# A change to a kernel

A Trainium2 kernel in raw Bass. Each change is traced through the code before it is run; then its result is given, and at the end why.

## The inputs

From the reference program:

~~~python
kernel_name = 'mk_gnn_preln_d1_gnn_r8_646952'
_drawn_inputs = setup_inputs
def setup_inputs(seed: int=0):
    np.random.seed(seed)
    _w = jnp.asarray
    def _rec_inputs():
        import jax
        import jax.numpy as jnp
        _gk = jax.random.key(seed)
        x = -0.000202 + 1 * jax.random.normal(jax.random.fold_in(_gk, 1), (12500, 64), jnp.float32)
        src = jax.random.randint(jax.random.fold_in(_gk, 2), (200000,), 0, 12500, jnp.int32)
        dst = jax.random.randint(jax.random.fold_in(_gk, 3), (200000,), 0, 12500, jnp.int32)
        _o = jnp.argsort(dst, stable=True)
        src = src[_o]
        dst = dst[_o]
        edge_attr_64 = -8.16379e-05 + 0.999858 * jax.random.normal(jax.random.fold_in(_gk, 12), (200000, 64), jnp.float32)
        return (x, src, dst, edge_attr_64)
    x, src, dst, edge_attr_64 = _rec_inputs()
    def _L0_gnn_setup():
        import jax, jax.numpy as jnp
        import numpy as np
        N_NODES = 12500
        N_EDGES = 200000
        IN_SIZE = 64
        OUT_SIZE = 64
        N_HEADS = 2
        NEG_SLOPE = 0.2
        BN_EPS = 1e-05
        key = jax.random.key(seed)
        ks = jax.random.split(key, 8)
        atom = jax.random.normal(ks[0], (N_NODES, IN_SIZE), dtype=jnp.float32)
        bond = jax.random.normal(ks[1], (N_EDGES, IN_SIZE), dtype=jnp.float32)
        W = jax.random.normal(ks[2], (IN_SIZE, OUT_SIZE * N_HEADS), dtype=jnp.float32) * 0.1
        attn_l = jax.random.normal(ks[3], (N_HEADS, OUT_SIZE), dtype=jnp.float32) * 0.1
        attn_r = jax.random.normal(ks[4], (N_HEADS, OUT_SIZE), dtype=jnp.float32) * 0.1
        bn_gamma = jnp.ones((OUT_SIZE,), dtype=jnp.float32)
        bn_beta = jnp.zeros((OUT_SIZE,), dtype=jnp.float32)
        src = jax.random.randint(ks[5], (N_EDGES,), 0, N_NODES, dtype=jnp.int32)
        dst = jax.random.randint(ks[6], (N_EDGES,), 0, N_NODES, dtype=jnp.int32)
        return {'atom': atom, 'bond': bond, 'W': W, 'attn_l': attn_l, 'attn_r': attn_r, 'bn_gamma': bn_gamma, 'bn_beta': bn_beta, 'src': src, 'dst': dst}
    _L0_gnn_all = _L0_gnn_setup()
    _L0_gnn_in = {k: v for k, v in _L0_gnn_all.items() if k in ('W', 'attn_l', 'attn_r', 'bn_gamma', 'bn_beta')}
    del _L0_gnn_all
    return {'x': x, 'src': src, 'dst': dst, 'edge_attr_64': edge_attr_64, 'L0_gnn_W': _L0_gnn_in['W'], 'L0_gnn_attn_l': _L0_gnn_in['attn_l'], 'L0_gnn_attn_r': _L0_gnn_in['attn_r'], 'L0_gnn_bn_gamma': _L0_gnn_in['bn_gamma'], 'L0_gnn_bn_beta': _L0_gnn_in['bn_beta']}
def setup_inputs(seed=0):
    import zlib
    import numpy as np
    out = dict(_drawn_inputs(seed))
    spreads = {'L0_gnn_bn_gamma': (1.0, 0.2), 'L0_gnn_bn_beta': (0.0, 0.1)}
    factors = {}
    for name, (base, spread) in spreads.items():
        noise = np.random.default_rng([zlib.crc32(name.encode()), seed]).standard_normal(out[name].shape)
        drawn = base * np.exp(spread * noise) if base else spread * noise
        out[name] = jnp.asarray(drawn.astype(out[name].dtype))
    for name, factor in factors.items():
        out[name] = (out[name] * factor).astype(out[name].dtype)
    return out
~~~

## The kernel

This version passes the check below. Parts that the changes do not touch are left out, as marked.

~~~python
import concourse.bass as bass
from concourse import mybir
from contextlib import ExitStack
N, E, F, H = 12500, 200000, 64, 2
P = 128
EPP = 2
GROUP = P * EPP
WIN = 32
CG = 16
CT = CG * EPP
NQ = 4
GQ, TQ = CG // NQ, CT // NQ
# ... lines 13 to 18 left out
NGP = NCH * CG
RP = 112
RG = NGP // RP
assert RP * RG == NGP
# ... lines 23 to 29 left out
EPAD = NGP * GROUP
# ... lines 31 to 36 left out
BIG = 1.0e37
NEG_SLOPE, LN_EPS, BN_EPS = 0.2, 1e-5, 1e-5
# ... lines 39 to 65 left out
def cols_upto(c):
    return sum(len(col_tiles(i)) for i in range(c + 1))
def col_batches_upto(c):
    n = cols_upto(c) * P // COL_BATCH
    return n - n // COL_ROUND, n // COL_ROUND
def row_tiles(c):
    if c < ROW_FIRST:
        return []
    if c == NCH - 1:
        return [(0, NGR - 1 - c * CG)]
    m = c - ROW_FIRST
    return [(EPP - 1, CG - 1)] if (m + 1) * ROW_SHARE // ROW_SPAN > m * ROW_SHARE // ROW_SPAN else []
ROW_CHUNKS = [c for c in range(NCH) if row_tiles(c)]
def rows_of_tile(c, j, g):
    return min(P, E - (c * CG + g) * GROUP - j * P)
def rows_due(n):
    return sum(rows_of_tile(c, *row_tiles(c)[0]) for c in ROW_CHUNKS[n % ROW_BUFS:n + 1:ROW_BUFS])
ZIN = NZ - 1
def z_upto(c):
    return max(0, min(c - LAG + 1 + 2 * (c == NCH - 1), ZIN))
def gnn_kernel(nc, x, src, dst, ea, w_l, gb_l, src_l, src_q, src_c, dst_l, dst_pad, dst_n, dst_r, base_l, base_q, base_o, ea_t, out):
    f32, i32, u8 = mybir.dt.float32, mybir.dt.int32, mybir.dt.uint8
    ALU, ACT, AX = mybir.AluOpType, mybir.ActivationFunctionType, mybir.AxisListType
    def view(ap, dims, off=0):
        return bass.AP(ap.tensor, ap.offset + off, [list(ap.ap[0])] + [list(d) for d in dims])
    with ExitStack() as ctx:
        def sb(name, shape, dt=f32):
            return ctx.enter_context(nc.sbuf_tensor(name, shape, dt))
        def sem(name):
            return ctx.enter_context(nc.semaphore(name))
        h_tab = nc.dram_tensor("h_tab", (N, FH), f32, kind="Internal").ap()
        er_tab = nc.dram_tensor("er_tab", ((EW_ROWS + WIN) * H,), f32, kind="Internal").ap()
        hT_tab = nc.dram_tensor("hT_tab", (F, N), f32, kind="Internal").ap()
        state_tab = nc.dram_tensor("state_tab", (N, SROW), f32, kind="Internal").ap()
        acc = sb("acc", [P, H, NACC])
        accf = acc[:, :, :].rearrange("p h n -> p (h n)")
        GS, ES, BS = CT * FH, CT * F1, CG // 2 * GROUP
        XR = GS + ES + BS
        work = sb("work", [P, XR + NZ * NR * F])
        assert XR <= NZ * NR * F and (NCH - 1) % 2 == 0 and EPP * NH == N
        gat = [view(work[:, :], [[CG * FH, EPP], [FH, CG], [1, FH]], i * XR) for i in range(2)]
        edge = [view(work[:, :], [[CG * F1, EPP], [F1, CG], [1, F1]], i * XR + GS) for i in range(2)]
        bt = [view(work[:, :], [[GROUP, CG // 2], [1, GROUP]], i * XR + GS + ES) for i in range(2)]
        xres = view(work[:, :], [[NR * F, NZ], [1, NR * F]], XR)
        zT = view(accf, [[NP_, NZ], [1, NP_]])
        Z_IN = NZ - 5
        HALF = F // H
        CP = P - HALF
        hT_cols = view(acc[CP:P, 0, :], [[NACC, H], [1, N]])
        onehot = sb("onehot", [P, CT, WIN])
        scaled = sb("scaled", [P, CT, H, WIN])
        ohT_i = sb("ohT_i", [P, NB4, GROUP], i32)
        ohT = ohT_i[:, :, :].bitcast(f32)
        srcI = sb("srcI", [P, NCH, EPP, CG], i32)
        rel_i = sb("rel_i", [P, NCH, EPP, CG], i32)
        rel = rel_i[:, :, :, :].bitcast(f32)
        er_run = sb("er_run", [P, NOG, WIN, H])
        er_idx = sb("er_idx", [P, NOG], i32)
        er_all = sb("er_all", [P, NOG * OWC])
        er_st = sb("er_st", [P, NB4, H, CG])
        own = sb("own", [P, NB4, CG])
        elh = sb("elh", [P, 2, EPP, H, CG])
        offs = sb("offs", [P, P], i32)
        coffs, coffs_t, coffs_u = (sb(n, [P, EPP * P], i32) for n in ("coffs", "coffs_t", "coffs_u"))
        row_tile = sb("row_tile", [P, ROW_BUFS, FH])
        cols = sb("cols", [P, COL_BUFS, H, P])
        col_w = sb("col_w", [P, H, H, CG])
        raw_mv = sb("raw_mv", [P, 2, EPP, CG])
        ident = sb("ident", [P, P])
        ones = sb("ones", [P, P])
        iota_i = sb("iota_i", [P, WIN], i32)
        part_i = sb("part_i", [P, 1], i32)
        part = sb("part", [P, 1])
        zero1 = sb("zero1", [P, 1])
        wlr = sb("wlr", [P, 2 * H])
        wlr2 = sb("wlr2", [P, EPP * 2 * H])
        wpair = sb("wpair", [P, CG // 2, H, CG])
        wb = sb("wb", [P, H, F])
        flag = sb("flag", [P, 1], i32)[BP:BP + 1]
        flag_n = sb("flag_n", [P, 2])[BP:BP + 1]
# ... lines 146 to 165 stand in the diff
        carry = sb("carry", [R2, 2, R2])
        cin, cout = (carry[0:1, i, :].rearrange("p (h g) -> p h g", h=H) for i in range(2))
        cc = sb("cc", [R2, 2, R2])
        fmax = sb("fmax", [1, H, 1])
        fdif = sb("fdif", [1, H])
        fexp = sb("fexp", [1, H])
        rden = sb("rden", [P, NR, H])
        zw = sb("zw", [P, NR, H, F])
        zn = sb("zn", [P, 2, NR, F])
        stats = sb("stats", [P, NZ * BN6 + 3])
        raw_stats = sb("raw_stats", [P, 2])
        pre = stats[:, PRE * BN6:PRE * BN6 + 3]
        fold = sb("fold", [P, 2, P])
        eps1 = sb("eps1", [P, 1])
        col = sb("col", [P, 9])
        BOTH, MU, AVG, DEV, VAR, STD, SCALE, SHIFT = (slice(a, b) for a, b in ((0, 2), (2, 3), (3, 4), (4, 5), (5, 6), (6, 7),
                                                                              (7, 8), (8, 9)))
        xln = view(accf, [[F, NB], [1, F]])
        tln = view(accf, [[F, NB], [1, F]], NB * F)
        GW = GROUP + 1
        hrow = view(accf, [[FH, NB], [1, FH]], 2 * NB * F)
        o = 2 * NB * F + NB * FH
        drw_i = view(accf, [[GW, RG], [1, GW]], o).bitcast(i32)
        taken = [o + RG * GW]
        def lend(*dims):
            size = 1
            for d in dims:
                size *= d
            taken[0] += size
            assert taken[0] <= H * NACC
            step_, ap = size, []
            for d in dims:
                step_ //= d
                ap.append([step_, d])
            return view(accf, ap, taken[0] - size)
        zrow = lend((EW_ROWS + WIN - N) * H)[0:1]
        wall, wtmp = lend(3, H * F), lend(H * F)
        Wd, alb, arb = (wall[:, i, :] for i in range(3))
        wB = lend(H, P)[0:F]
        odd = view(accf, [[GROUP, RG], [1, GROUP]], NB * F)[0:RP]
        assert RG * GROUP <= NB * F
        odd_n, wide = lend(2), lend(RG)
        ln_a, ln_b, er = lend(NB), lend(NB), lend(NB, H)
        g_mean, g_var = raw_mv[:, 0], raw_mv[:, 1]
        base_b, base_4 = lend(NGP).bitcast(i32), lend(NCH, NB4).bitcast(i32)
        prod = view(scaled[:, :, :, :], [[CG * F, EPP], [F, CG], [1, F]])
        due = lend(3, NCH - LAG)[BP:BP + 1]
        due_all = lend(NCH - LAG).bitcast(i32)
        due_i = due_all[BP:BP + 1]
        CLEAR = [(taken[0], H * NACC), (0, NB * F), (NB * F, 2 * NB * F), (2 * NB * F, taken[0])]
        given = [0]
        def piece(*dims):
            size = 1
            for d in dims:
                size *= d
            given[0] += size
            assert given[0] <= XR
            step_, ap = size, []
            for d in dims:
                step_ //= d
                ap.append([step_, d])
            return view(work[:, :], ap, given[0] - size)[0:GT]
        g_src, g_dst, g_to, g_row_i = (piece(n).bitcast(i32) for n in (1, 1, 1, GT))
        g_row, g_same, g_apart, g_below, g_tmp = (piece(GT) for _ in range(5))
        g_dstf, g_dup, g_h, g_ea, g_er = piece(1), piece(1), piece(FH), piece(F), piece(H)
        g_e, g_prod, g_s, g_diag, g_sb = piece(F1), piece(F), piece(H), piece(H, GT), piece(H, GT)
        g_mx, g_dif, g_ex, g_u = piece(H), piece(2 * H), piece(2 * H), piece(H, F1)
        g_old, g_new, g_init = piece(SROW), piece(SROW), piece(SROW)
        pt = [ctx.enter_context(nc.psum_tensor(f"pt{i}", [P, 512], f32)) for i in range(2)]
        p_s = ctx.enter_context(nc.psum_tensor("p_s", [P, 512], f32))
        p_m = ctx.enter_context(nc.psum_tensor("p_m", [P, 512], f32))
        p_r = ctx.enter_context(nc.psum_tensor("p_r", [P, 512], f32))
        p_q = ctx.enter_context(nc.psum_tensor("p_q", [P, 512], f32))
        po = [ctx.enter_context(nc.psum_tensor(f"po{i}", [P, 512], f32)) for i in range(2)]
        sT_ps = p_s[0:R2, 0:GROUP]
        p_e = p_m[:, 0:H * CT].rearrange("p (h j g) -> p h j g", h=H, j=EPP)
        fb_ps = p_m[0:F1, 64:64 + H]
        tgt = p_m[:, 128:128 + NCH * NB4]
        iota = p_m[:, 512 - WIN:512]
        sL = p_r[0:R2, 0:GROUP]
        drow = p_r[0:R2, 0:GROUP + 2]
        mx_ps = p_r[0:R2, GROUP:2 * GROUP]
# ... lines 248 to 318 left out
        scores_ok = sem("scores_ok")
# ... lines 320 to 425 left out
        def _(sp):
# ... lines 427 to 443 left out
            sp.dma_start(base_b, bass.AP(base_l.tensor, 0, [[0, P], [1, NGP]])).then_inc(base_in, 16)
# ... lines 445 to 524 left out
        def _(pool):
# ... lines 526 to 590 left out
            for q in range(NOG):
                n = min(P, NGP - q * P)
# ... lines 593 to 625 left out
        def _(act):
# ... lines 627 to 695 left out
            def load_cols(c):
                b0 = COL_ROUND * (c - COL_FIRST + 2)
                for cc, j, r0 in col_batches[b0:b0 + COL_BATCHES[0]]:
                    n = cols_upto(cc - 1) + j
                    if n >= COL_BUFS:
                        act.wait_ge(cols_read, n - COL_BUFS + 1)
                    for i, r in enumerate(col_regs(cc, j * P + r0, j * P + r0 + COL_BATCH, ENG.Activation), r0):
# ... lines 703 to 759 left out
        def _(pe):
# ... lines 761 to 819 left out
            def bond_scores(c):
                if c:
                    pe.wait_ge(scores_ok, c)
                for i in range(CG // 2):
                    m = mm(sT_ps, wpair[:, i, :, :].rearrange("p h g -> p (h g)"), bt[c % 2][:, i, :],
                           start=(i == 0), stop=False, skip_group_check=True)
                m.then_inc(bond_scored, 1)
            def col_scores(c):
                for j, g in col_tiles(c):
                    for i in range(H):
                        m = mm(sT_ps[:, j * P:(j + 1) * P], col_w[0:HALF, i, :, :].rearrange("p h g -> p (h g)"),
# ... lines 831 to 833 left out
            def own_turn():
                pe.wait_ge(own_in, 16 * NOG)
                for q in range(NOG):
                    n, cs = min(P, NGP - q * P), min(OC, NCH - q * OC)
# ... lines 838 to 843 left out
            def near_scores(c):
                pe.wait_ge(near_ok, c + 1)
                for b in range(NB4):
                    m = mm(sT_ps, er_st[:, b, :, :].rearrange("p h g -> p (h g)"), ohT[:, b, :], start=False, stop=False,
                           skip_group_check=True)
                m.then_inc(er_added, 1)
            def far_scores(c):
                pe.wait_ge(elh_ok, NQ * (c + 1))
                for j in range(EPP):
                    m = mm(sT_ps[:, j * P:(j + 1) * P], elh[:, c % 2, j, :, :].rearrange("p h g -> p (h g)"), ident[:, :],
# ... lines 854 to 870 left out
            def chunk(c):
# ... lines 872 to 890 left out
                for j in range(EPP):
                    m = nc.tensor.transpose(p_e[:, :, j, :], pT[:, j * P:(j + 1) * P], ident[0:R2, 0:R2])
# ... lines 893 to 970 left out
        def _(dve):
            v = nc.vector
            done = [v_steps, 0]
            def step(ins):
                done[1] += 1
                ins.then_inc(done[0], 1)
                dve.wait_ge(done[0], done[1])
            def also(ins):
                done[1] += 1
                ins.then_inc(done[0], 1)
# ... lines 981 to 990 left out
            step(v.memset(ends[:, :, :], 0.0))
            step(v.memset(carry[:, :, :], 0.0))
# ... lines 993 to 997 left out
            step(v.memset(tail_in[:, :, 0:1], -BIG))
            step(v.memset(head_in[:, :, CG:CG + 1], -BIG))
# ... lines 1000 to 1013 left out
            def make_e(c, k):
# ... lines 1015 to 1024 left out
                for rows_h, js, g0, g1 in rows_of(c, k):
                    added = v.tensor_tensor(edge[q][:, js, g0:g1, 0:F], rows_h[:, :, :, 0:F],
                                            turned[:, js, g0 - GQ * k:g1 - GQ * k, :], ALU.add)
# ... lines 1028 to 1035 left out
            def centred(c):
# ... lines 1037 to 1039 left out
                step(v.tensor_reduce(g_mean, h, AX.X, ALU.add))
# ... lines 1041 to 1043 left out
            def normalised(c):
                h = gat[c][:, :, :, 0:F]
                dve.wait_ge(raw_squared, c + 1)
                step(v.tensor_reduce(g_var, prod, AX.X, ALU.add))
                step(v.tensor_scalar(g_var, g_var, 1.0 / F, LN_EPS, ALU.mult, ALU.add))
# ... lines 1049 to 1052 left out
            def scored(c):
                h = gat[c][:, :, :, 0:F]
                for hd in range(H):
                    step(v.tensor_tensor(prod, h, view(wb_ps[:, hd * F:(hd + 1) * F], [[0, EPP], [0, CG], [1, F]]),
                                         ALU.mult))
                    step(v.tensor_reduce(gat[c][:, :, :, F + hd], prod, AX.X, ALU.add))
            def centre(i):
                b0, b1 = QS[i]
                dve.wait_ge(x_in[i], 32)
                step(v.tensor_reduce(ln_a[0:NP_, b0:b1], xln[0:NP_, b0:b1], AX.X, ALU.add))
# ... lines 1063 to 1066 left out
            def variance(i):
                b0, b1 = QS[i]
                dve.wait_ge(ln_squared, i + 1)
                step(v.tensor_reduce(ln_a[0:NP_, b0:b1], xln[0:NP_, b0:b1], AX.X, ALU.add))
                step(v.tensor_scalar(ln_a[0:NP_, b0:b1], ln_a[0:NP_, b0:b1], 1.0 / F, LN_EPS, ALU.mult, ALU.add))
# ... lines 1072 to 1082 left out
            for i, ab in enumerate((alb, arb)):
                step(v.tensor_tensor(wtmp[:, :], Wd[:, :], ab[:, :], ALU.mult))
                step(v.tensor_reduce(wlr[:, i * H:(i + 1) * H], wtmp[:, :].rearrange("p (h d) -> p h d", h=H), AX.X, ALU.add))
# ... lines 1086 to 1112 left out
            for a in range(CG // NB4):
                w = slice(a * WIN, (a + 1) * WIN)
                step(v.tensor_scalar(tgt[w], base_4[w].rearrange("p c b -> p (c b)"), part[w], float(-a * WIN),
                                     ALU.add, ALU.add))
            dve.wait_ge(drw_in, 16)
            step(v.tensor_tensor(odd, drw_i[0:RP, :, 1:GW], drw_i[0:RP, :, 0:GROUP], ALU.is_lt))
            step(v.tensor_reduce(odd_n[0:RP, 0:1], odd, AX.XY, ALU.add))
            step(v.tensor_tensor(wide[0:RP], drw_i[0:RP, :, GROUP - 1], drw_i[0:RP, :, 0], ALU.subtract))
            step(v.tensor_scalar(wide[0:RP], wide[0:RP], float(WIN), None, ALU.is_ge))
            step(v.tensor_reduce(odd_n[0:RP, 1:2], wide[0:RP], AX.X, ALU.add))
            step(v.tensor_tensor(odd_n[0:RP, 0:1], odd_n[0:RP, 0:1], odd_n[0:RP, 1:2], ALU.add))
# ... lines 1124 to 1135 left out
            def penalties(c):
                dve.wait_ge(drow_in, 16 * (c + 1))
                step(v.tensor_copy(drow, drow_i[:, :]))
                v.tensor_tensor(pen[:, :], drow_i[:, 1:GROUP + 2], drow[:, 0:GROUP + 1], ALU.not_equal).then_inc(drow_free, 1)
                own = drow[:, 1:GROUP + 1]
                also(v.tensor_scalar(pen_first[:, :], own, drow[:, 1:2], -BIG, ALU.not_equal, ALU.mult))
                also(v.tensor_scalar(pen_last[:, :], own, drow[:, GROUP:GROUP + 1], -BIG, ALU.not_equal, ALU.mult))
                also(v.tensor_scalar(ends[:, LINKF, 0:1], drow[:, GROUP:GROUP + 1], drow[:, 0:1], -BIG,
                                     ALU.not_equal, ALU.mult))
                step(v.tensor_scalar(ends[:, LINKB, 0:1], drow[:, 1:2], drow[:, GROUP + 1:GROUP + 2], -BIG,
                                     ALU.not_equal, ALU.mult))
                dve.wait_ge(drow_free, c + 1)
                step(v.tensor_scalar(pen[:, :], pen[:, :], -BIG, None, ALU.mult))
                step(v.tensor_copy(view(ends[:, CONNF, :], [[(CONNB - CONNF) * R2, 2], [1, 1]]), view(pen[:, :], [[GROUP, 2], [1, 1]])))
# ... lines 1150 to 1152 left out
            def make_near(c):
                dve.wait_ge(near_in, 16 * (c + 1))
                also(v.tensor_tensor(ohT, ohT_i[:, :, :], view(tgt[:, c * NB4:(c + 1) * NB4], [[1, NB4], [0, GROUP]]),
# ... lines 1156 to 1174 left out
            penalties(0)
            centred(1)
            normalised(1)
            dve.wait_ge(own_turned, 1)
            whole = NCH // OC
            step(v.tensor_copy(er_all[:, 0:whole * OWC], po[0][:, 0:whole * OWC]))
            step(v.tensor_copy(view(er_all[:, :], [[OC * NB4, H], [1, NCH % OC * NB4]], whole * OWC),
                               view(po[0][:, :], [[OC * NB4, H], [1, NCH % OC * NB4]], whole * OWC)))
            make_near(0)
            scored(1)
            for k in range(NQ):
                make_e(1, k)
            dve.wait_ge(ident_ok, 1)
            step(v.tensor_tensor(fold[:, 0, :].rearrange("p (r f) -> p r f", r=NR), view(ident[:, :], [[0, NR], [1, F]]),
                                 view(ident[:, :], [[0, NR], [1, F]], F), ALU.add))
            step(v.tensor_scalar(fold[:, 0, :], fold[:, 0, :], 1.0 / NR, None, ALU.mult))
            step(v.tensor_tensor(fold[:, 1, :], ident[:, :], fold[:, 0, :], ALU.subtract))
            node, t, u = (a[0:NCH, :] for a in (coffs, coffs_t, coffs_u))
            dve.wait_ge(coffs_in, 16)
            step(v.tensor_scalar(t, node, 1311.0, None, ALU.mult))
            step(v.tensor_scalar(t, t, 17, None, ALU.logical_shift_right))
            step(v.scalar_tensor_tensor(node, t, -float(NB), node, ALU.mult, ALU.add))
            step(v.tensor_scalar(u, node, 0.0, None, ALU.is_lt))
            step(v.tensor_tensor(t, t, u, ALU.subtract))
            step(v.scalar_tensor_tensor(node, u, float(NB), node, ALU.mult, ALU.add))
            step(v.tensor_scalar(u, node, 1, None, ALU.bitwise_and))
            step(v.tensor_scalar(node, node, 1, None, ALU.logical_shift_right))
            step(v.scalar_tensor_tensor(t, node, float(NP_), t, ALU.mult, ALU.add))
            step(v.scalar_tensor_tensor(node, u, float(NH), t, ALU.mult, ALU.add))
            signal(coffs_ok)
            def z_block(b, made, read, turned):
                z = z_bank(b)[0:NP_, :]
                n, zb = zw[0:NP_], zn[0:NP_, b % 2]
                dve.wait_ge(made, b + 1)
                step(v.tensor_scalar(rden[0:NP_], view(z, [[H * F1, NR], [F1, H]], F), 1e-30, float(H), ALU.max, ALU.mult))
                step(v.reciprocal(rden[0:NP_], rden[0:NP_]))
                step(v.tensor_tensor(n, view(z, [[H * F1, NR], [F1, H], [1, F]]),
                                     view(rden[0:NP_, 0, :], [[H, NR], [1, H], [0, F]]), ALU.mult))
                if b >= 2:
                    dve.wait_ge(turned, b - 1)
                v.tensor_tensor(zb, n[:, :, 0, :], n[:, :, 1, :], ALU.add).then_inc(read, 1)
            def z_stat(b, kept):
                dve.wait_ge(kept, b + 1)
                at = b * BN6 + (3 if b >= PRE else 0)
                also(v.bn_stats(stats[:, at:at + BN6], zT[:, b, :]))
            def z_stat_halves(b):
                dve.wait_ge(zT_ok, b + 1)
                at = b * BN6 + (3 if b >= PRE else 0)
                for r in range(NR):
                    also(v.bn_stats(stats[r * F:(r + 1) * F, at:at + BN6], acc[0:F, r, b * NP_:(b + 1) * NP_]))
            def pre_stats():
                dve.wait_ge(done[0], done[1])
                step(v.bn_aggr(raw_stats[:, :], stats[:, 0:PRE * BN6]))
                also(v.tensor_copy(pre[:, 1:2], raw_stats[:, 0:1]))
                also(v.tensor_scalar(pre[:, 2:3], raw_stats[:, 1:2], float(PRE * NP_), None, ALU.mult))
            last_base = []
            def load_cols(c, i):
                if c == COL_FIRST - 2:
                    dve.wait_ge(cols_table_in, 32)
                b0 = COL_ROUND * (c - COL_FIRST + 2) + COL_BATCHES[0] + i
                for cc, j, r0 in col_batches[b0:b0 + 1]:
                    n = cols_upto(cc - 1) + j
                    if n >= COL_BUFS:
                        dve.wait_ge(cols_read, n - COL_BUFS + 1)
                    for i, r in enumerate(col_regs(cc, j * P + r0, j * P + r0 + COL_BATCH, ENG.DVE), r0):
                        copied = v.tensor_copy(view(cols[0:HALF, n % COL_BUFS, 0, i:i + 1], [[P, H]]),
                                               view(acc[CP:P, 0, bass.ds(r, 1)], [[NACC, H]]))
                    copied.then_inc(cols_dve_ok, 1)
            def chunk(c):
                last = c == NCH - 1
                if last:
                    base = last_base
                    z_block(NZ - 4, z_made, z_ok, zT_made)
                    make_e(c, NQ - 2)
                    make_e(c, NQ - 1)
                else:
                    if c >= RAW:
                        make_e(c, NQ - 1)
                    for b in z_seen(c):
                        z_block(b, z_made, z_ok, zT_made)
# ... lines 1255 to 1268 stand in the diff
                for hd in range(H):
                    also(v.tensor_tensor_scan(tail_in[:, hd, 1:CG + 1], rw(LINKF, hd), rw(TAILC, hd),
                                              tail_in[:, hd, 0:1], ALU.add, ALU.max))
                    (step if hd else also)(v.tensor_tensor_scan(view(head_in[:, hd, :], [[-1, CG]], CG - 1),
                                              view(rw(LINKB, hd), [[-1, CG]], CG - 1),
                                              view(rw(HEADC, hd), [[-1, CG]], CG - 1), -BIG, ALU.add, ALU.max))
                also(v.tensor_tensor(cin, tail_in[:, :, 0:CG],
                                     rows[0:1, CONNF, :].rearrange("p (h g) -> p h g", h=H), ALU.add))
                step(v.tensor_tensor(cout, head_in[:, :, 1:CG + 1],
                                     rows[0:1, CONNB, :].rearrange("p (h g) -> p h g", h=H), ALU.add))
                step(v.tensor_tensor(fmax[:, :, :], cin[:, :, 0:1], head_in[:, :, 0:1], ALU.max))
# ... lines 1280 to 1287 stand in the diff
                    z_block(NZ - 3, z_made, z_ok, zT_made)
                else:
                    also(v.tensor_copy(tail_in[:, :, 0:1], tail_in[:, :, CG:CG + 1]))
                    base += base_regs(c, 4, 8)
                if RAW <= c + 1 < NCH:
                    make_e(c + 1, 0)
                if last:
                    z_stat(NZ - 5, zT_ok)
                dve.wait_ge(p_turned, c + 1)
                if c:
                    dve.wait_ge(sums_made, 2 * c)
                if last:
                    for g0, g1 in sums_of(c):
                        for j in range(EPP):
                            t0, n = j * CG + g0, g1 - g0
                            part_ok = v.tensor_tensor(scaled[:, t0:t0 + n, :, :], view(onehot[:, t0:t0 + n, :], [[WIN, n], [0, H], [1, WIN]]),
                                                      view(p_m[:, t0:t0 + 1], [[1, n], [CT, H], [0, WIN]]), ALU.mult)
                        part_ok.then_inc(scaled_ok, 1)
                    z_stat(NZ - 4, zT_ok)
                    z_stat(NZ - 3, zT_ok)
                else:
                    v.tensor_tensor(scaled[:, :, :, :], view(onehot[:, :, :], [[WIN, CT], [0, H], [1, WIN]]),
                                    view(p_m[:, 0:H * CT], [[1, CT], [CT, H], [0, WIN]]), ALU.mult).then_inc(scaled_ok, 1)
                    base += base_regs(c, 8, CG)
                if c + 1 < NCH:
                    make_near(c + 1)
                if c == NCH - 2:
                    dve.wait_ge(scaled_ok, c + 1)
                    make_onehot(c + 1)
                    z_block(NZ - 5, z_made, z_ok, zT_made)
                for b in z_seen(c) if not last else []:
                    z_stat_halves(b)
                if RAW <= c + 1 < NCH - 1:
                    make_e(c + 1, 1)
                if c + 1 < NCH:
                    penalties(c + 1)
                if c == 0:
                    dve.wait_ge(acc_zeroed, len(CLEAR))
                dve.wait_ge(open_all, c + 1)
                at = acc[0:F1, :, bass.ds(base[0], 1)]
                if c:
                    dve.wait_ge(sums_added, 2 * c)
                also(v.tensor_tensor(at, at, fb_ps.unsqueeze(2), ALU.mult))
                for i, (g0, g1) in enumerate(sums_of(c)):
                    dve.wait_ge(sums_made, 2 * c + i + 1)
                    for g in range(g0, g1):
                        at = acc[0:F1, :, bass.ds(base[g], WIN)]
                        bank, w0 = sum_home(c, g)
                        added = v.tensor_tensor(at, at, bank[0:F1, w0:w0 + H * WIN].rearrange("p (h w) -> p h w", h=H),
                                                ALU.add)
                        if i and g == g0:
                            added.wait_op(sums_added, 2 * c + i, "sem-ge")
                        else:
                            added.wait_op(done[0], done[1], "sem-ge")
                        if g + 1 < g1:
                            also(added)
                        else:
                            added.then_inc(sums_added, 1)
                    if i < COL_BATCHES[1] and COL_FIRST - 2 <= c < NCH - 2:
                        load_cols(c, i)
                    if g1 == 8 and RAW <= c + 1 < NCH:
                        make_e(c + 1, 2 if c + 1 < NCH - 1 else 1)
            def closing():
                last_base[:] = base_regs(NCH - 1, 0, CG)
                pre_stats()
                chunk(NCH - 2)
                chunk(NCH - 1)
                z_block(NZ - 2, z_made, z_ok, zT_made)
                z_block(NZ - 1, z_made, z_ok, zT_made)
                z_stat(NZ - 2, zT_ok)
                dve.wait_ge(zT_made, NZ)
                v.bn_stats(stats[:, (NZ - 1) * BN6 + 3:NZ * BN6 + 3], z_turned(NZ - 1)).then_inc(last_read, 1)
            for i in range(2):
                dve.wait_ge(hT_out[i], 32 * len(HT[i::4]))
            for c in range(NCH - 2):
                chunk(c)
            reached = done[1]
            with if_flag(dve, ENG.DVE):
                closing()
                def run(_):
                    dve.drain()
                run(v.memset(g_init[:, 0:H], -BIG))
# ... lines 1370 to 1372 left out
                with dve.Fori(0, E // GT) as i:
# ... lines 1374 to 1378 left out
                    run(v.tensor_scalar(g_apart, g_row, g_dstf, -BIG, ALU.not_equal, ALU.mult))
# ... lines 1380 to 1382 left out
                    run(v.scalar_tensor_tensor(g_to, g_dup, float(N), g_dstf, ALU.mult, ALU.add))
                    dve.wait_ge(q_h, i * 16 + 16)
                    dve.wait_ge(q_ea, i * 16 + 16)
                    run(v.tensor_tensor(g_e[:, 0:F], g_h[:, 0:F], g_ea, ALU.add))
                    for hd in range(H):
                        run(v.tensor_tensor(g_prod, g_e[:, 0:F], wb[0:GT, hd, :], ALU.mult))
                        run(v.tensor_reduce(g_s[:, hd:hd + 1], g_prod, AX.X, ALU.add))
                    dve.wait_ge(q_er, i * 16 + 16)
                    run(v.tensor_tensor(g_s, g_s, g_er, ALU.add))
                    run(v.scalar_tensor_tensor(g_s, g_s, NEG_SLOPE, g_s, ALU.mult, ALU.max))
# ... lines 1393 to 1396 left out
                    run(v.tensor_tensor(g_sb, p_s[0:GT, 0:H * GT].rearrange("p (h e) -> p h e", h=H),
                                        view(g_apart, [[0, H], [1, GT]]), ALU.add))
# ... lines 1399 to 1410 left out
                    for hd in range(H):
                        c0 = H + hd * F1
                        run(v.scalar_tensor_tensor(g_new[:, c0:c0 + F1], g_old[:, c0:c0 + F1], g_ex[:, H + hd:H + hd + 1],
                                                   p_m[0:GT, hd * F1:(hd + 1) * F1], ALU.mult, ALU.add))
# ... lines 1415 to 1439 left out
            v.scalar_tensor_tensor(col[:, VAR], col[:, DEV], col[:, DEV], col[:, AVG], ALU.mult, ALU.add).then_inc(bn_step, 1)
# ... lines 1441 to 1444 left out
            v.scalar_tensor_tensor(col[:, SHIFT], col[:, SCALE], col[:, MU], gb[:, 1:2], ALU.mult, ALU.add).then_inc(bn_ok, 1)
            dve.wait_ge(xres_in, 32)
            for n, (b0, b1) in enumerate(TURN):
                dve.wait_ge(z_back, n + 1)
                v.scalar_tensor_tensor(xres[0:NP_, b0:b1], view(out_banks[n % len(out_banks)][0:NP_, :],
                                                                [[NR * F, b1 - b0], [1, NR * F]]), 0.0,
                                       xres[0:NP_, b0:b1], ALU.max, ALU.add).then_inc(y_ok, 1)
_INS = ["x", "src", "dst", "edge_attr_64"]
def kernel(**inputs):
# ... lines 1454 to 1483 left out
    base_p[:NGP] = lay["base_l"]
# ... lines 1485 to 1496 left out
~~~

## The check

Each version is built for the chip and then run in the instruction-level simulator with its race detector on. The run must end, and the outputs must be finite and agree with the reference within bounds. A version can fail by a data race, a semaphore race, a deadlock, NaN or inf, wrong values, a read of memory that it has not written, or a refusal by the build. The simulator fills memory that was never written with NaN and refuses most reads of bytes that still belong to an earlier tile. The race detector takes semaphore waits and drains, with what follows from them, as order. Queue order serves between TensorE's matmuls and transposes, except in the row-tile case below; on another engine it does not order a compute instruction's write after an earlier compute instruction's read, whatever the distance. It also counts as data races, when nothing orders them, two engines on one PSUM bank and 32-partition quadrant, reads included; two matmuls from different row tiles of one tiling mode into one bank and quadrant; and two Pool instructions in which different Q7 cores both read or both write the same 16 partitions, the cores being counted from each operand's start partition. A wait on an engine's compute instruction covers its earlier compute instructions. Most reads of SBUF or PSUM bytes last written under another tensor's name are refused, padding included.

## Change 1, to the kernel above

~~~diff
--- before.py
+++ after.py
@@ -146,20 +146,22 @@
         wz = sb("wz", [F1, H, F1])
         gb = sb("gb", [P, 2])
         R2 = H * CG
-        s_low = sb("s_low", [R2, GROUP])
         sdif = sb("sdif", [R2, GROUP])
         pT = sb("pT", [R2, GROUP])
         drow_i = sb("drow_i", [R2, GROUP + 2], i32)
         pen = sb("pen", [R2, GROUP + 1])
         pen_first = sb("pen_first", [R2, GROUP])
         pen_last = sb("pen_last", [R2, GROUP])
-        lanes = sb("lanes", [P, max(3 * GROUP, NGP)])
-        scans = lanes[0:R2, 0:2 * GROUP]
-        fw, bw = scans[:, 0:GROUP], scans[:, GROUP:2 * GROUP]
-        mx = lanes[0:R2, 2 * GROUP:3 * GROUP]
+        TAILC, CONNF, LINKF, CONNB, LINKB, HEADC = range(6)
+        ENDS0 = GROUP
+        HEAD0 = ENDS0 + HEADC * R2
+        MX0 = HEAD0 + GROUP
+        lanes = sb("lanes", [P, max(MX0 + GROUP, NGP)])
+        fw = lanes[0:R2, ENDS0 - GROUP + 1:ENDS0 + 1]
+        bw = lanes[0:R2, HEAD0:HEAD0 + GROUP]
+        mx = lanes[0:R2, MX0:MX0 + GROUP]
+        ends = lanes[0:R2, ENDS0:ENDS0 + 6 * R2].rearrange("p (i r) -> p i r", i=6)
         bases = lanes[BP:BP + 1, 0:NGP].bitcast(i32)
-        TAILC, HEADC, CONNF, LINKF, CONNB, LINKB = range(6)
-        ends = sb("ends", [R2, 6, R2])
         rows = sb("rows", [R2, 6, R2])
         tail_in = sb("tail_in", [1, H, CG + 1])
         head_in = sb("head_in", [1, H, CG + 1])
@@ -1255,14 +1257,11 @@
                     make_onehot(c)
                     base = base_regs(c, 0, 4)
                 dve.wait_ge(scores_made, c + 1)
-                step(v.tensor_scalar(s_low[:, :], sT_ps, NEG_SLOPE, None, ALU.mult))
-                v.tensor_tensor(sL, sT_ps, s_low[:, :], ALU.max).then_inc(scores_ok, 1)
+                v.scalar_tensor_tensor(sL, sT_ps, NEG_SLOPE, sT_ps, ALU.mult, ALU.max).then_inc(scores_ok, 1)
                 dve.wait_ge(scores_ok, c + 1)
-                also(v.tensor_tensor_scan(fw, pen[:, 0:GROUP], sL, -BIG, ALU.add, ALU.max))
+                step(v.tensor_tensor_scan(fw, pen[:, 0:GROUP], sL, -BIG, ALU.add, ALU.max))
                 step(v.tensor_tensor_scan(view(bw, [[-1, GROUP]], GROUP - 1), view(pen[:, :], [[-1, GROUP]], GROUP),
-                                          view(sL, [[-1, GROUP]], GROUP - 1), -BIG, ALU.add, ALU.max))
-                step(v.tensor_copy(view(ends[:, TAILC, :], [[(HEADC - TAILC) * R2, 2], [1, 1]]),
-                                   view(scans[:, :], [[1, 2], [1, 1]], GROUP - 1)))
+                                          view(fw, [[-1, GROUP]], GROUP - 1), -BIG, ALU.add, ALU.max))
                 step(v.transpose(rows[:, :, :].rearrange("p i r -> p (i r)"), ends[:, :, :].rearrange("p i r -> p (i r)")))
                 def rw(i, hd):
                     return rows[0:1, i, hd * CG:(hd + 1) * CG]
@@ -1280,8 +1279,7 @@
                 step(v.tensor_tensor(fdif[:, :], cin[:, :, 0], fmax[:, :, 0], ALU.subtract))
                 signal(open_diff)
                 also(v.transpose(cc[:, :, :].rearrange("p i r -> p (i r)"), carry[:, :, :].rearrange("p i r -> p (i r)")))
-                step(v.tensor_tensor(mx_ps, fw, bw, ALU.max))
-                step(v.scalar_tensor_tensor(mx_ps, pen_first[:, :], cc[:, 0, 0:1], mx_ps, ALU.add, ALU.max))
+                step(v.scalar_tensor_tensor(mx_ps, pen_first[:, :], cc[:, 0, 0:1], bw, ALU.add, ALU.max))
                 step(v.scalar_tensor_tensor(mx[:, :], pen_last[:, :], cc[:, 1, 0:1], mx_ps, ALU.add, ALU.max))
                 v.tensor_tensor(sdif[:, :], sL, mx[:, :], ALU.subtract).then_inc(diff_ok, 1)
                 if last:
~~~

### Trace

1. Hunks in diff order.
 - Hunk 1: `s_low` and the separate `ends` tensor are removed. `lanes` widens to `max(MX0 + GROUP, NGP)`. `fw`, `bw`, `mx` and `ends` become windows of `lanes[0:R2]`. The six indices are renumbered TAILC, CONNF, LINKF, CONNB, LINKB, HEADC = 0..5.
 - Hunk 2a: the leaky ReLU becomes one `scalar_tensor_tensor` from `sT_ps` (p_s) to `sL` (p_r); one `step` goes.
 - Hunk 2b: the forward scan becomes `step`, the backward scan reads `fw` instead of `sL`, and the copy into `ends` goes.
 - Hunk 3: `step(v.tensor_tensor(mx_ps, fw, bw, ALU.max))` goes, and the next instruction reads `bw` in place of `mx_ps`.

2. Layout of `lanes`. GROUP = 256 and R2 = 32.
 - ENDS0 = 256, HEAD0 = 256 + 5*32 = 416, MX0 = 672, and the last column used is 927.
 - `fw` is columns 1..256, `ends` 256..447, `bw` 416..671, `mx` 672..927.
 - `fw[255]` is column 256 = `ends[:, 0, 0]` (TAILC). `bw[0]` is column 416 = `ends[:, 5, 0]` (HEADC). The removed copy is therefore replaced by placement.
 - NGP = 784: 782 groups cover 200000 edges, rounded up to 49 chunks of 16. The width goes from 784 to 928 floats, 576 B more per partition, against 1024 B and 768 B released. Space closes.

3. Does the overlap of `bw` with slot 5 spoil the transpose? Columns 417..447 now hold `bw[1..31]` where `ends` once held zeros. The transpose works on 32x32 blocks, so `rows[p, i, r] = ends[r, i, p]`. Consumers take `rows[0:1, i, ...]`, which needs only column 0 of each slot: 256, 288, 320, 352, 384 and 416. The other rows are not read in the printed lines. The contents are right.

4. Are all the bytes that the transpose reads written under the name `lanes`? `step(v.memset(ends[:, :, :], 0.0))` covers columns 256..447 on partitions 0..31 through the new alias. The scans then write 256 and 416..447, and `penalties` writes column 0 of slots 1..4. Closed.

5. Does `penalties` still address the right slots? `(CONNB - CONNF) * R2` was (4-2)*32 and is (3-1)*32 = 64. The pair `pen[0]`, `pen[256]` lands in columns 288 and 352, CONNF and CONNB. LINKF is at 320 and LINKB at 384. None of these lies in `fw` or `bw`. `bases` sits on partition BP, whose value is in a left-out line; the old scans already crossed its columns on partitions 0..31, so the widening adds no new partition.

6. Does the scan over `fw` compute the same maxima? At position i, the backward scan takes `pen[i+1]`, adds it to the value at i+1, and takes the maximum with `fw[i]`. At the end of a segment `fw` is the whole segment's maximum, and zero penalties carry it back to the segment's first element. At a boundary, -1e37 cuts it off. At i = 255 the initial -BIG plus `pen[256]` is at least -2e37, finite. So `bw` already equals the old `max(fw, bw)`, `bw[0]` is the old head maximum, and removing the `tensor_tensor` is sound in value. `fw` is now a `step`, so the backward scan reads finished data.

7. The new leaky ReLU: `v.scalar_tensor_tensor(sL, sT_ps, NEG_SLOPE, sT_ps, ALU.mult, ALU.max)`. Both tensor inputs are in p_s. The Trainium skill's PSUM page allows one PSUM tensor input per VectorE instruction and states that a second is read as zeros without an error. The result would then be max(0.2*s, 0): a score of 1 becomes 0.2 and a score of -1 becomes 0 instead of -0.2. The old pair passed one input through SBUF (`s_low`). This is a fault of values; whether the build refuses it does not follow from these lines.

8. Waits lost with the removed ReLU step. Its wait on `done` stood before `sL` was written. The new instruction is followed by `dve.wait_ge(scores_ok, c + 1)`, which covers earlier VectorE work, and the preceding uses of p_r in `penalties` end in `step`s. The PE's wait on `scores_ok` in `bond_scores` still follows the last read of p_s. Closed.

9. Waits lost with the removed maximum. The helper `also` increments `done` and does not wait; `step` increments and waits after its own instruction. The old order was:
 - `also(v.transpose(cc..., carry...))`
 - `step(v.tensor_tensor(mx_ps, fw, bw, ALU.max))`, whose trailing wait also covered the transpose
 - `step(v.scalar_tensor_tensor(mx_ps, pen_first[:, :], cc[:, 0, 0:1], mx_ps, ...))`

 The new order puts the last directly behind the first.

10. Is anything left between the writer and reader of `cc`? The diff prints the three lines in sequence: `signal(open_diff)`, the `also` transpose, then `step(v.scalar_tensor_tensor(mx_ps, pen_first[:, :], cc[:, 0, 0:1], bw, ...))`. The signal precedes the transpose and cannot cover it. Take k as the `done` count before the transpose: its completion makes it k+1, but no wait for k+1 stands before the read. The wait issued by the reader's own `step` is for k+2 and comes after the read. So the transpose writes `cc[:, 0, 0]` while the next instruction may fetch it as a pointer scalar.

11. Could the Vector queue itself order the pair? The Trainium skill's VectorE page denies it: the pipeline drain does not make a same-engine read-after-write safe, and a `[P,1]` result used as the next instruction's per-partition scalar was read stale in every trial. The check takes waits and drains as order and gives queue order only to TensorE. The pair repeats in every `chunk(c)`, from c = 0 to c = 48.

12. Other operands there: `pen_first` and `bw` were finished behind earlier `step`s, and both are SBUF starting at partition 0. The second use, `cc[:, 1, 0:1]`, follows a `step` and is ordered. The earlier read of `mx_ps` in the previous chunk ended in a `step` too. Only the first `cc` read is exposed.

13. Weighing. The unordered transpose-to-scalar access to `cc` is met in chunk 0 on every schedule and is a data race. The two-PSUM-input ReLU of step 7 executes earlier, but shows as wrong outputs at the comparison, or as a refusal if the builder tests for it. The layout, the reordered slots and the new scan hold. The forecast is a data race on `cc`, with a build refusal or wrong values as the alternatives.

Verdict before the run: it fails with a data race (chance of passing: 4 in 100).

### Result

The version was refused by the build.

~~~text
AssertionError: scalar_tensor_tensor: in0 and in1 cannot both be in PSUM; an instruction reads at most one non-scalar input from PSUM (copy one to SBUF first)
  line 1492, in kernel: gnn_kernel(nc, *args)
  line 972, in gnn_kernel: @block.vector
  line 1361, in _: chunk(c)
  line 1260, in chunk: v.scalar_tensor_tensor(sL, sT_ps, NEG_SLOPE, sT_ps, ALU.mult, ALU.max).then_inc(scores_ok, 1)
~~~

## Trying a fix

Step 7 found it: in the message, in0 and in1 of line 1260 are both sT_ps, in PSUM bank p_s. One operand must pass through SBUF; bw is free until the backward scan. Steps 9 to 11 show a second fault, the unawaited cc transpose, mended too.

~~~diff
--- before.py
+++ after.py
@@ -1258,5 +1258,6 @@
                     base = base_regs(c, 0, 4)
                 dve.wait_ge(scores_made, c + 1)
-                v.scalar_tensor_tensor(sL, sT_ps, NEG_SLOPE, sT_ps, ALU.mult, ALU.max).then_inc(scores_ok, 1)
+                step(v.tensor_scalar(bw, sT_ps, NEG_SLOPE, None, ALU.mult))
+                v.tensor_tensor(sL, sT_ps, bw, ALU.max).then_inc(scores_ok, 1)
                 dve.wait_ge(scores_ok, c + 1)
                 step(v.tensor_tensor_scan(fw, pen[:, 0:GROUP], sL, -BIG, ALU.add, ALU.max))
@@ -1279,5 +1280,5 @@
                 step(v.tensor_tensor(fdif[:, :], cin[:, :, 0], fmax[:, :, 0], ALU.subtract))
                 signal(open_diff)
-                also(v.transpose(cc[:, :, :].rearrange("p i r -> p (i r)"), carry[:, :, :].rearrange("p i r -> p (i r)")))
+                step(v.transpose(cc[:, :, :].rearrange("p i r -> p (i r)"), carry[:, :, :].rearrange("p i r -> p (i r)")))
                 step(v.scalar_tensor_tensor(mx_ps, pen_first[:, :], cc[:, 0, 0:1], bw, ALU.add, ALU.max))
                 step(v.scalar_tensor_tensor(mx[:, :], pen_last[:, :], cc[:, 1, 0:1], mx_ps, ALU.add, ALU.max))
~~~

Each ReLU instruction now reads at most one PSUM tensor. The previous reader of bw ended in a step, and the wait on scores_ok stands before the scans, so the scratch use is ordered and costs no space. The transpose into cc is awaited before its scalar read. The remaining risk is a left-out line that uses lanes, or a dependency that the removed instructions carried; neither looks likely. Chance of passing: 88 in 100.

The patched version passed the check.

The pass shows that the build accepts the patched version and that it passes in the simulator; it was not run on a chip. Sending the scaled scores through `bw` keeps `s_low` removed but gives up the fused ReLU. The `step` on the `cc` transpose was not tested alone, so its need is argued, not proven. Keeping `also` and moving the transpose above the `fmax` step would do as well, as the waits there cover it.

## Why change 1 failed

The Trainium skill's PSUM page sets the limit: a VectorE instruction takes at most one tensor input from PSUM, pointer scalars not counted. Naming the same tensor twice does not make it one input. Before the change, `s_low` in SBUF carried one of the two operands.

The second hazard falls under the VectorE page's rule that the pipeline drain does not make a same-engine read after a write safe; this pair needs a wait or an explicit drain. Before the change, the `step` of the removed maximum gave that wait. No run reached this hazard: the refusal came first, and the passing version already has the wait.

On a chip. The build refuses this version, so no program exists and nothing reaches a chip.

The trace in hindsight. Step 7 cited the right rule, then closed with "whether the build refuses it does not follow from these lines" and treated it as a fault of values. Step 13 then ranked the `cc` race first. The check lists a refusal by the build as its own failure, and `p_s` is printed as a `psum_tensor`. A possible refusal precedes any execution, so it had to be ranked ahead of a race in chunk 0. The value sketched in step 7, max(0.2*s, 0), was never reached.

Steps 9 to 11 hold by the printed code, but no run shows how the checker would report that race. The layout arithmetic of steps 2 to 5 recounts correctly, and the pass bears out the scan argument of step 6.

To carry over. For any VectorE instruction with two tensor inputs, such as one made by fusing two instructions, check the memory of both: at most one may be in PSUM, even when both name the same tensor; pointer scalars do not count, nor do the inputs of the `MATCH_VALUE_LOAD` + `FIND_INDEX_8` and `MATCH_VALUE_LOAD` + `MATCH_REPLACE_8` pairs. Rank a disallowed operand, which the build can refuse, ahead of any race that needs the program to run.
